# Flow control of the transposed-adjacency PSUM banks in the graph-attention aggregation loop, moved from a separate free-bank semaphore to the mask-completion count

A Trainium2 kernel in raw Bass, reviewed for correctness before it was run.

## The reference

~~~python
import numpy as np
import jax
import jax.numpy as jnp
def _softmax(x, axis=-1):
    return jax.nn.softmax(x, axis=axis)
def _gelu(x):
    return jax.nn.gelu(x, approximate=True)
def _silu(x):
    return jax.nn.silu(x)
def _sigmoid(x):
    return jax.nn.sigmoid(x)
def _layernorm(x, axis=-1, eps=1e-05):
    m = jnp.mean(x, axis=axis, keepdims=True)
    v = jnp.var(x, axis=axis, keepdims=True)
    return (x - m) / jnp.sqrt(v + eps)
def _scatter_add(tgt, idx, src, axis=0):
    return tgt.at[idx].add(src)
def _segment_sum(src, seg, n):
    return jax.ops.segment_sum(src, seg, n)
kernel_name = 'mk_adj_ffn_d1_adj_r2_eef210'
def setup_inputs(seed: int=0):
    np.random.seed(seed)
    _w = jnp.asarray
    def _rec_inputs():
        import jax
        import jax.numpy as jnp
        _gk = jax.random.key(seed)
        x = -0.0005207 + 1.001 * jax.random.normal(jax.random.fold_in(_gk, 1), (4096, 128), jnp.float32)
        _a = jax.random.bernoulli(jax.random.fold_in(_gk, 2), 0.000976562, (4096, 4096))
        _a = jnp.logical_or(_a, jnp.swapaxes(_a, -1, -2))
        _a = jnp.logical_or(_a, jnp.eye(4096, dtype=bool))
        _af = _a.astype(jnp.float32)
        adj = _af
        return (x, adj)
    x, adj = _rec_inputs()
    def _L0_gnn_setup():
        import jax, jax.numpy as jnp
        import numpy as np
        N = 4096
        IN_DIM = 256
        HID = 128
        REL_DIM = 128
        key = jax.random.key(seed)
        ks = jax.random.split(key, 8)
        s = 1.0 / np.sqrt(IN_DIM)
        return {'relation': jax.random.normal(ks[0], (N, REL_DIM), dtype=jnp.float32), 'context': jax.random.normal(ks[1], (N, IN_DIM), dtype=jnp.float32), 'adj_tensor': jax.random.randint(ks[2], (N, N), 0, 2).astype(jnp.float32), 'W_common': jax.random.normal(ks[3], (HID, IN_DIM), dtype=jnp.float32) * s, 'w_left': jax.random.normal(ks[4], (HID,), dtype=jnp.float32) * (1.0 / np.sqrt(HID)), 'b_left': jax.random.normal(ks[5], (), dtype=jnp.float32) * 0.01, 'w_right': jax.random.normal(ks[6], (HID,), dtype=jnp.float32) * (1.0 / np.sqrt(HID)), 'b_right': jax.random.normal(ks[7], (), dtype=jnp.float32) * 0.01}
    _L0_gnn_all = _L0_gnn_setup()
    _L0_gnn_in = {k: v for k, v in _L0_gnn_all.items() if k in ('context', 'W_common', 'w_left', 'b_left', 'w_right', 'b_right')}
    del _L0_gnn_all
    def _L0_ffn_setup():
        import jax, jax.numpy as jnp
        import numpy as np
        TOP_K = 2
        LN_EPS = 1e-05
        key = jax.random.key(seed)
        ks = jax.random.split(key, 8)
        B, S, D, E, H = (16, 512, 128, 8, 512)
        x = jax.random.normal(ks[0], (B, S, D), dtype=jnp.float32)
        Wr = jax.random.normal(ks[1], (D, E), dtype=jnp.float32) * 0.1
        br = jnp.zeros((E,), dtype=jnp.float32)
        ln_g = jnp.ones((E, D), dtype=jnp.float32)
        ln_b = jnp.zeros((E, D), dtype=jnp.float32)
        W1 = jax.random.normal(ks[2], (E, D, H), dtype=jnp.float32) * (1.0 / np.sqrt(D))
        b1 = jnp.zeros((E, H), dtype=jnp.float32)
        W2 = jax.random.normal(ks[3], (E, H, D), dtype=jnp.float32) * (1.0 / np.sqrt(H))
        b2 = jnp.zeros((E, D), dtype=jnp.float32)
        return {'x': x, 'Wr': Wr, 'br': br, 'ln_g': ln_g, 'ln_b': ln_b, 'W1': W1, 'b1': b1, 'W2': W2, 'b2': b2}
    _L0_ffn_all = _L0_ffn_setup()
    _L0_ffn_in = {k: v for k, v in _L0_ffn_all.items() if k in ('Wr', 'br', 'ln_g', 'ln_b', 'W1', 'b1', 'W2', 'b2')}
    del _L0_ffn_all
    return {'x': x, 'adj': adj, 'L0_gnn_context': _L0_gnn_in['context'], 'L0_gnn_W_common': _L0_gnn_in['W_common'], 'L0_gnn_w_left': _L0_gnn_in['w_left'], 'L0_gnn_b_left': _L0_gnn_in['b_left'], 'L0_gnn_w_right': _L0_gnn_in['w_right'], 'L0_gnn_b_right': _L0_gnn_in['b_right'], 'L0_ffn_Wr': _L0_ffn_in['Wr'], 'L0_ffn_br': _L0_ffn_in['br'], 'L0_ffn_ln_g': _L0_ffn_in['ln_g'], 'L0_ffn_ln_b': _L0_ffn_in['ln_b'], 'L0_ffn_W1': _L0_ffn_in['W1'], 'L0_ffn_b1': _L0_ffn_in['b1'], 'L0_ffn_W2': _L0_ffn_in['W2'], 'L0_ffn_b2': _L0_ffn_in['b2']}
def reference(x, adj, L0_gnn_context, L0_gnn_W_common, L0_gnn_w_left, L0_gnn_b_left, L0_gnn_w_right, L0_gnn_b_right, L0_ffn_Wr, L0_ffn_br, L0_ffn_ln_g, L0_ffn_ln_b, L0_ffn_W1, L0_ffn_b1, L0_ffn_W2, L0_ffn_b2):
    import jax
    import jax.numpy as jnp
    def _L0_gnn_ref(relation, context, adj_tensor, W_common, w_left, b_left, w_right, b_right):
        import jax, jax.numpy as jnp
        import numpy as np
        N = 4096
        IN_DIM = 256
        HID = 128
        REL_DIM = 128
        in_fts = context @ W_common.T
        left = in_fts @ w_left + b_left
        right = in_fts @ w_right + b_right
        logits = left[:, None] + right[None, :]
        logits = jnp.where(logits >= 0, logits, 0.2 * logits)
        logits = jnp.where(adj_tensor <= 0.0, -jnp.inf, logits)
        coefs = jax.nn.softmax(logits, axis=-1)
        x = coefs @ relation
        return jax.nn.relu(x)
    def _L0_ffn_ref(x, Wr, br, ln_g, ln_b, W1, b1, W2, b2):
        import jax, jax.numpy as jnp
        import numpy as np
        TOP_K = 2
        LN_EPS = 1e-05
        B, S, D = x.shape
        N = B * S
        xt = x.reshape(N, D)
        logits = xt @ Wr + br
        probs = jax.nn.softmax(logits, axis=-1)
        top_p, top_idx = jax.lax.top_k(probs, TOP_K)
        weights = top_p / top_p.sum(axis=-1, keepdims=True)
        mu = xt.mean(axis=-1, keepdims=True)
        var = ((xt - mu) ** 2).mean(axis=-1, keepdims=True)
        xn = (xt - mu) * jax.lax.rsqrt(var + LN_EPS)
        xe = xn[None, :, :] * ln_g[:, None, :] + ln_b[:, None, :]
        h = jax.nn.gelu(jnp.einsum('end,edh->enh', xe, W1) + b1[:, None, :], approximate=False)
        y = jnp.einsum('enh,ehd->end', h, W2) + b2[:, None, :]
        y_tok = jnp.transpose(y, (1, 0, 2))
        sel = jnp.take_along_axis(y_tok, top_idx[:, :, None], axis=1)
        out = (weights[:, :, None] * sel).sum(axis=1)
        return out.reshape(B, S, D)
    x = x + _L0_gnn_ref(_layernorm(x, axis=-1), L0_gnn_context, adj, L0_gnn_W_common, L0_gnn_w_left, L0_gnn_b_left, L0_gnn_w_right, L0_gnn_b_right)
    x = x + _L0_ffn_ref(_layernorm(x, axis=-1)[None], L0_ffn_Wr, L0_ffn_br, L0_ffn_ln_g, L0_ffn_ln_b, L0_ffn_W1, L0_ffn_b1, L0_ffn_W2, L0_ffn_b2)[0]
    return x
_drawn_inputs = setup_inputs
def setup_inputs(seed=0):
    import zlib
    import numpy as np
    out = dict(_drawn_inputs(seed))
    spreads = {'L0_ffn_br': (0.0, 0.1),
     'L0_ffn_ln_g': (1.0, 0.2),
     'L0_ffn_ln_b': (0.0, 0.1),
     'L0_ffn_b1': (0.0, 0.1),
     'L0_ffn_b2': (0.0, 0.1)}
    factors = {}
    for name, (base, spread) in spreads.items():
        noise = np.random.default_rng([zlib.crc32(name.encode()), seed]).standard_normal(out[name].shape)
        drawn = base * np.exp(spread * noise) if base else spread * noise
        out[name] = jnp.asarray(drawn.astype(out[name].dtype))
    for name, factor in factors.items():
        out[name] = (out[name] * factor).astype(out[name].dtype)
    return out
~~~

## The kernel before

This version deadlocked:

~~~text
DeadlockException: Deadlock detected!
simulate(): machine quiescent with 30 timeline(s) still parked — deadlock:
  core 0 I-1690: parked on DeviceAcquire { device: Engine { engine: PE, component: WAIT_STAGE }, role: OTHER, parts: DeviceParts { mask: 65535, mode: 0 } }
  core 0 I-1690: parked on SemWait { wait: SyncWait { sync_type: semaphore, id: 135, ant_name: Some("tr_free"), wait_mode: sem_ge_reg, wait_value: None, wait_reg: Some("PE_tmp_1687") }, receive_overhead_ns: 29 }
  core 0 I-1691: parked on DeviceAcquire { device: Engine { engine: PE, component: WAIT_STAGE }, role: OTHER, parts: DeviceParts { mask: 65535, mode: 0 } }
  core 0 I-1692: parked on DeviceAcquire { device: Engine { engine: PE, component: WAIT_STAGE }, role: OTHER, parts: DeviceParts { mask: 65535, mode: 0 } }
  core 0 I-1693: parked on DeviceAcquire { device: Engine { engine: PE, component: WAIT_STAGE }, role: OTHER, parts: DeviceParts { mask: 65535, mode: 0 } }
  core 0 I-1695: parked on DeviceAcquire { device: Engine { engine: PE, component: WAIT_STAGE }, role: OTHER, parts: DeviceParts { mask: 65535, mode: 0 } }
  core 0 I-1696: parked on DeviceAcquire { device: Engine { engine: PE, component: WAIT_STAGE }, role: OTHER, parts: DeviceParts { mask: 65535, mode: 0 } }
  core 0 I-1697: parked on DeviceAcquire { device: Engine { engine: PE, component: WAIT_STAGE }, role: OTHER, parts: DeviceParts { mask: 65535, mode: 0 } }
[cut]
~~~

~~~python
import concourse.bass as bass
from concourse import mybir
from contextlib import ExitStack
FP32 = mybir.dt.float32
U32 = mybir.dt.uint32
ALU = mybir.AluOpType
ACT = mybir.ActivationFunctionType
AX_X = mybir.AxisListType.X
P = 128
N = 4096
D = 128
T = N // P
KC = 256 // P
IT = 4
G = T // IT
GI = IT * P
JC = 512
C = N // JC
JB = JC // P
RING = 4
NB = N // P
E = 8
H = 512
HB = H // P
DA = D + 1
SLOPE = 0.2
EPS = 1e-5
class Count:
    def __init__(self, engine, sem):
        self.engine, self.sem, self.base, self.n = engine, sem, 0, 0
    def __call__(self, instruction):
        instruction.then_inc(self.sem, 1)
        self.n += 1
        self.wait()
    def mark(self, instruction):
        instruction.then_inc(self.sem, 1)
        self.n += 1
    def wait(self):
        self.engine.wait_ge(self.sem, self.base + self.n)
    def enter(self, i, per_step):
        self.outside, self.per_step = self.base + self.n, per_step
        self.base, self.n = self.outside + i * per_step, 0
    def leave(self, steps):
        assert self.n == self.per_step, (self.n, self.per_step)
        self.base, self.n = self.outside + steps * self.per_step, 0
def build(nc, x, adj, context, W_common, w_left, b_left, w_right, b_right,
          Wr, br, ln_g, ln_b, W1, b1, W2, b2, out):
    ctx = ExitStack()
    with ctx:
        def sb(name, shape, dt=FP32):
            return ctx.enter_context(nc.sbuf_tensor(name, shape, dt))
        def sem(name):
            return ctx.enter_context(nc.semaphore(name))
        ring = sb("adj_ring", [P, RING, IT, JC])
        xt = sb("x_rows", [P, T, D])
        xh = sb("x_norm_aug", [P, T, DA])
        xn = sb("tokens_norm", [P, T, D])
        beta_row = sb("beta_row", [P, N])
        wide = sb("wide", [P, 2 * E * H])
        ctx_sb = wide[:, :].rearrange("p (t k) -> p t k", t=T)
        w1 = wide[:, 0:E * H].rearrange("p (e h) -> p e h", e=E)
        w2 = wide[:, E * H:2 * E * H].rearrange("p (e k d) -> p e k d", e=E, k=HB)
        b1_row = sb("b1_row", [P, E, H])
        b2_row = sb("b2_row", [P, E, D])
        gagg = sb("graph_sums", [P, T, DA])
        wbuf = sb("w_buf", [P, 4, GI])
        pbuf = sb("p_buf", [P, 4, GI])
        ident = sb("ident", [P, P])
        ones = sb("ones", [P, P])
        diag = sb("diag", [P, IT, P])
        wc_sb = sb("w_common", [P, KC * P])
        wlr = sb("w_left_right", [P, 2])
        wck = sb("w_folded", [P, KC, 2])
        blr = sb("b_left_right", [P, 2])
        ctxT = sb("context_T", [P, 2, IT, P])
        lr = sb("left_right", [P, T, 2])
        rmax = sb("r_max", [P, 4])
        uv = sb("u_v", [P, 2, T])
        beta = sb("beta", [P, T])
        stats = sb("stats", [P, T, 6])
        ms = sb("mean_scratch", [P, 6, T])
        half = sb("minus_half", [P, T])
        wr_sb = sb("w_router", [P, E])
        br_row = sb("br_row", [P, E])
        iota8 = sb("iota8", [P, E])
        y1 = sb("y1", [P, IT, D])
        yT = sb("yT", [P, GI])
        lg = sb("logits", [P, IT, E])
        top = sb("top", [P, IT, 8])
        topi = sb("topi", [P, IT, 8], U32)
        topf = sb("topf", [P, IT, 8])
        gw = sb("gate_w", [P, IT, 2])
        gs = sb("gate_s", [P, 4, IT, E])
        gates = sb("gates", [P, T, E])
        rden = sb("rden", [P, IT])
        hold = sb("hold", [P, 1])
        gcol = sb("ln_g_col", [P, E])
        bcol = sb("ln_b_col", [P, E])
        xs = sb("token_tile", [P, 2, D])
        xT = sb("token_tile_T", [P, 2, P])
        hb = ring[:, 0, 0:2]
        hg = ring[:, 1, 0:2]
        hT = ring[:, 2, 0:2]
        yb = sb("y_biased", [P, 2, D])
        gt = sb("gate_tile", [P, 2, E])
        yo = sb("y_out", [P, 2, D])
        ps = ctx.enter_context(nc.psum_tensor("psum", [P, 8, 512], FP32))
        ld_small, ld_ctx, ld_x, ld_w, ld_bias = (sem(s) for s in ("ld_small", "ld_ctx", "ld_x", "ld_w", "ld_bias"))
        adj_ld = [sem(f"adj_loaded{i}") for i in range(RING)]
        adj_used = sem("adj_used")
        consts = sem("consts_ready")
        dve_own, act_own, pool_own = sem("dve_own"), sem("act_own"), sem("pool_own")
        folded, folded_sb = sem("folded"), sem("folded_sb")
        ctxT_ps, ctxT_sb, ctxT_used = sem("ctxT_ps"), sem("ctxT_sb"), sem("ctxT_used")
        lr_ps, rowmax, allmax, u_ready, bexp_in, bexp = (sem(s) for s in ("lr_ps", "rowmax", "allmax", "u_ready", "beta_in", "beta_ready"))
        diag_ready, brow_ps, brow_sb = sem("diag_ready"), sem("brow_ps"), sem("brow_sb")
        var_ready, rstd_ready, xh_ready = sem("var_ready"), sem("rstd_ready"), sem("xh_ready")
        lnb_ps, bias_ready = sem("lnb_ps"), sem("bias_ready")
        turned, masked, tr_free, p_free = sem("adj_turned"), sem("masked"), sem("tr_free"), sem("p_free")
        sums_done, sums_free, sums_saved = sem("sums_done"), sem("sums_free"), sem("sums_saved")
        y_ready, yT_ps, yT_sb, lg_ps, lg_in, lg_exp = (sem(s) for s in ("y_ready", "yT_ps", "yT_sb", "lg_ps", "lg_in", "lg_exp"))
        routed = sem("routed")
        xs_ready, xs_turned, xT_sb, xT_used = sem("xs_ready"), sem("xs_turned"), sem("xT_sb"), sem("xT_used")
        h_ps, h_bias, h_gelu, h_turned, hT_sb, y_ps, y_taken = (sem(s) for s in ("h_ps", "h_bias", "h_gelu", "h_turned", "hT_sb", "y_ps", "y_taken"))
        tile_done, stored = sem("tile_done"), sem("stored")
        adj_v = adj.rearrange("(g i p) (c j) -> g c p i j", p=P, i=IT, j=JC)
        out_v = out.rearrange("(t p) d -> t p d", p=P)
        block = ctx.enter_context(nc.Block())
        @block.sync
        def _(sp):
            def load(g, c):
                sp.dma_start(ring[:, c % RING], adj_v[g, c]).then_inc(adj_ld[c % RING], 16)
            sp.dma_start(wlr[:, 0:1], w_left.rearrange("(h o) -> h o", o=1)).then_inc(ld_small, 16)
            sp.dma_start(wlr[:, 1:2], w_right.rearrange("(h o) -> h o", o=1)).then_inc(ld_small, 16)
            sp.dma_start(wc_sb[:], W_common).then_inc(ld_small, 16)
            for col, b in ((0, b_left), (1, b_right)):
                sp.dma_start(blr[:, col:col + 1], b.rearrange("(a o) -> a o", a=1).broadcast_to([P, 1])).then_inc(ld_small, 16)
            sp.dma_start(ctx_sb, context.rearrange("(t p) k -> p t k", p=P)).then_inc(ld_ctx, 16)
            sp.dma_start(xt[:], x.rearrange("(t p) d -> p t d", p=P)).then_inc(ld_x, 16)
            for c in range(RING):
                load(0, c)
            sp.wait_ge(ctxT_ps, T // 2)
            sp.dma_start(w1, W1.rearrange("e d h -> d e h")).then_inc(ld_w, 16)
            sp.dma_start(w2, W2.rearrange("e (k p) d -> p e k d", p=P)).then_inc(ld_w, 16)
            with sp.Fori(0, G - 1) as g:
                for c in range(C):
                    sp.wait_ge(turned, g * NB + (c + 1) * JB)
                    load(g + (1 if c >= C - RING else 0), (c + RING) % C)
            for c in range(C - RING):
                sp.wait_ge(turned, (G - 1) * NB + (c + 1) * JB)
                load(G - 1, c + RING)
            with sp.Fori(0, T // 2) as h:
                for k in range(2):
                    sp.wait_ge(tile_done, 2 * h + (k + 1))
                    sp.dma_start(out_v[2 * h + k], yo[:, k]).then_inc(stored, 16)
            sp.wait_ge(stored, 16 * T + 32)
        @block.gpsimd
        def _(pool):
            own = Count(pool, pool_own)
            own(nc.gpsimd.memset(ones[:], 1.0))
            nc.gpsimd.affine_select(out=ident[:], in_=ones[:], compare_op=ALU.is_equal, fill=0.0, base=0,
                                    pattern=[[-1, P]], channel_multiplier=1).then_inc(consts, 1)
            nc.gpsimd.memset(half[:], -0.5).then_inc(consts, 1)
            nc.gpsimd.iota(iota8[:], pattern=[[1, E]], base=0, channel_multiplier=0,
                           allow_small_or_imprecise_dtypes=True).then_inc(consts, 1)
            own(nc.gpsimd.memset(xh[:, :, D:DA], 1.0))
            nc.gpsimd.memset(pbuf[:, 0, 0:1], 0.0).then_inc(p_free, 4)
            nc.gpsimd.memset(pbuf[:, 0, 1:2], 0.0).then_inc(tr_free, 3)
            nc.gpsimd.memset(pbuf[:, 0, 2:3], 0.0).then_inc(sums_free, 1)
            nc.gpsimd.memset(pbuf[:, 0, 3:4], 0.0).then_inc(stored, 32)
            pool.dma_start(wr_sb[:], Wr).then_inc(ld_bias, 16)
            with nc.allow_non_contiguous_dma(reason="1024 elements each"):
                pool.dma_start(gcol[:], ln_g.rearrange("e d -> d e")).then_inc(ld_bias, 16)
                pool.dma_start(bcol[:], ln_b.rearrange("e d -> d e")).then_inc(ld_bias, 16)
            pool.dma_start(br_row[:], br.rearrange("(a e) -> a e", a=1).broadcast_to([P, E])).then_inc(ld_bias, 16)
            pool.dma_start(b2_row[:].rearrange("p e d -> p (e d)"),
                           b2.rearrange("(a e) d -> a (e d)", a=1).broadcast_to([P, E * D])).then_inc(ld_bias, 16)
            pool.dma_start(b1_row[:].rearrange("p e h -> p (e h)"),
                           b1.rearrange("(a e) h -> a (e h)", a=1).broadcast_to([P, E * H])).then_inc(ld_bias, 16)
            pool.wait_ge(var_ready, 1)
            pool.wait_ge(consts, 2)
            nc.gpsimd.tensor_tensor(ms[:, 5, :], ms[:, 4, :], half[:], ALU.pow).then_inc(rstd_ready, 1)
            pool.wait_ge(rowmax, 1)
            nc.gpsimd.partition_all_reduce(rmax[:, 1:2], rmax[:, 0:1], P, bass.bass_isa.ReduceOp.max).then_inc(allmax, 1)
            with pool.Fori(0, G) as g:
                for k in range(2):
                    pool.wait_ge(var_ready, 2 * g + (k + 2))
                    nc.gpsimd.tensor_tensor(ms[:, 5, 0:IT], ms[:, 4, 0:IT], half[:, 0:IT], ALU.pow).then_inc(rstd_ready, 1)
            pool.wait_ge(routed, G)
            for k in range(2):
                nc.gpsimd.tensor_copy(gt[:, k], gates[:, k]).then_inc(xs_ready, 1)
                nc.gpsimd.tensor_copy(xs[:, k], xn[:, k]).then_inc(xs_ready, 1)
            with pool.Fori(0, T // 2 - 1) as h:
                for k in range(2):
                    pool.wait_ge(tile_done, 2 * h + (k + 1))
                    nc.gpsimd.tensor_copy(gt[:, k], gates[:, 2 * h + (k + 2)]).then_inc(xs_ready, 1)
                    nc.gpsimd.tensor_copy(xs[:, k], xn[:, 2 * h + (k + 2)]).then_inc(xs_ready, 1)
        @block.scalar
        def _(act):
            own = Count(act, act_own)
            for n in range(T // 2):
                act.wait_ge(ctxT_ps, n + 1)
                if n >= 2:
                    act.wait_ge(ctxT_used, n - 1)
                nc.scalar.activation(ctxT[:, n % 2].rearrange("p a b -> p (a b)"), ps[:, 5 + n % 2], ACT.Copy).then_inc(ctxT_sb, 1)
            act.wait_ge(allmax, 2)
            nc.scalar.activation(uv[:, 0], lr[:, :, 1], ACT.Exp, bias=rmax[:, 2:3]).then_inc(u_ready, 1)
            nc.scalar.activation(uv[:, 1], lr[:, :, 1], ACT.Exp, bias=rmax[:, 3:4], scale=SLOPE).then_inc(u_ready, 1)
            act.wait_ge(bexp_in, 1)
            nc.scalar.activation(beta[:], ms[:, 0, :], ACT.Exp, scale=SLOPE - 1.0).then_inc(bexp, 1)
            for g in range(G):
                act.wait_ge(brow_ps, g + 1)
                nc.scalar.activation(beta_row[:, g * GI:(g + 1) * GI], ps[:, 5 + g % 2], ACT.Copy).then_inc(brow_sb, 1)
            with act.Fori(0, G) as g:
                act.wait_ge(p_free, g * NB + (NB + 4))
                nc.scalar.activation(gagg[:, bass.ds(IT * g, IT)].rearrange("p (a b) d -> p a (b d)", a=2),
                                     ps[:, 0:2, 0:2 * DA], ACT.Copy).then_inc(sums_free, 1)
            act.wait_ge(sums_free, G + 1)
            nc.scalar.activation(rden[0:1, 0:1], ones[0:1, 0:1], ACT.Copy).then_inc(sums_saved, 1)
            with act.Fori(0, G) as g:
                act.wait_ge(yT_ps, g + 1)
                nc.scalar.activation(yT[:], ps[:, 5], ACT.Copy).then_inc(yT_sb, 1)
                act.wait_ge(lg_in, g + 1)
                nc.scalar.activation(lg[:].rearrange("p a e -> p (a e)"), gs[:, 0].rearrange("p a e -> p (a e)"), ACT.Exp).then_inc(lg_exp, 1)
            with act.Fori(0, T // 2) as h:
                for k in range(2):
                    act.wait_ge(xs_turned, 2 * h + (k + 1))
                    nc.scalar.activation(xT[:, k], ps[:, 7, 0:P], ACT.Copy).then_inc(xT_sb, 1)
                    for e in range(E):
                        s = (2 * h + k) * E + e
                        act.wait_ge(h_bias, s + 1)
                        nc.scalar.activation(hg[:, e % 2], hb[:, e % 2], ACT.Gelu).then_inc(h_gelu, 1)
        @block.vector
        def _(dve):
            own = Count(dve, dve_own)
            def centre(n):
                v = [stats[:, 0:n, k] for k in range(6)]
                m = [ms[:, k, 0:n] for k in range(6)]
                own.mark(nc.vector.tensor_tensor(m[0], v[1], v[4], ALU.add))
                own.mark(nc.vector.tensor_tensor(m[1], v[1], v[4], ALU.subtract))
                own(nc.vector.tensor_tensor(m[2], v[2], v[5], ALU.add))
                own.mark(nc.vector.tensor_scalar(m[3], m[0], 0.5, None, ALU.mult))
                own(nc.vector.tensor_tensor(m[5], m[1], m[1], ALU.mult))
                own(nc.vector.scalar_tensor_tensor(m[0], m[5], D / 4.0, m[2], ALU.mult, ALU.add))
                nc.vector.tensor_scalar(m[4], m[0], 1.0 / D, EPS, ALU.mult, ALU.add).then_inc(var_ready, 1)
            dve.wait_ge(ld_x, 16)
            for t in range(T):
                own.mark(nc.vector.bn_stats(stats[:, t], xt[:, t]))
            own.wait()
            centre(T)
            dve.wait_ge(rstd_ready, 1)
            for t in range(T):
                own.mark(nc.vector.tensor_scalar(xh[:, t, 0:D], xt[:, t], ms[:, 3, t:t + 1], ms[:, 5, t:t + 1],
                                                 ALU.subtract, ALU.mult))
            own.wait()
            dve.wait_ge(folded, 1)
            nc.vector.tensor_copy(wck[:].rearrange("p k o -> p (k o)"), ps[:, 7, 0:2 * KC]).then_inc(folded_sb, 1)
            dve.wait_ge(ctxT_used, T // 2)
            dve.wait_ge(ld_small, 5 * 16)
            for o in range(2):
                own.mark(nc.vector.tensor_scalar(lr[:, :, o], ps[:, 7, 2 * KC:2 * KC + 2 * T].rearrange("p (t o) -> p o t", o=2)[:, o],
                                                 blr[:, o:o + 1], None, ALU.add))
            own.wait()
            nc.vector.reduce_max(rmax[:, 0:1], lr[:, :, 1], AX_X).then_inc(rowmax, 1)
            dve.wait_ge(allmax, 1)
            own.mark(nc.vector.tensor_scalar(rmax[:, 2:3], rmax[:, 1:2], -1.0, None, ALU.mult))
            nc.vector.tensor_scalar(rmax[:, 3:4], rmax[:, 1:2], -SLOPE, None, ALU.mult).then_inc(allmax, 1)
            nc.vector.tensor_scalar(ms[:, 0, :], lr[:, :, 0], rmax[:, 1:2], 0.0, ALU.add, ALU.max).then_inc(bexp_in, 1)
            dve.wait_ge(bexp, 1)
            dve.wait_ge(consts, 1)
            for g in range(G):
                if g:
                    dve.wait_ge(brow_ps, g)
                for i in range(IT):
                    last = nc.vector.tensor_scalar(diag[:, i], ident[:], beta[:, g * IT + i:g * IT + i + 1], None, ALU.mult)
                    last.then_inc(diag_ready, 1)
            dve.wait_ge(u_ready, 2)
            dve.wait_ge(brow_sb, G)
            with dve.Fori(0, G) as g:
                own.enter(g, NB)
                def weigh(b):
                    own.mark(nc.vector.tensor_scalar(wbuf[:, b % 4], beta_row[:, bass.ds(g * GI, GI)],
                                                     uv[:, 1, b:b + 1], uv[:, 0, b:b + 1], ALU.mult, ALU.max))
                weigh(0)
                for b in range(NB):
                    dve.wait_ge(dve_own, own.base + (b + 1))
                    if b + 1 < NB:
                        if b >= 3:
                            dve.wait_ge(masked, g * NB + (b - 2))
                        weigh(b + 1)
                    dve.wait_ge(turned, g * NB + (b + 1))
                    dve.wait_ge(p_free, g * NB + (b + 1))
                    nc.vector.scalar_tensor_tensor(pbuf[:, b % 4], ps[:, 2 + b % 3], 0.0, wbuf[:, b % 4],
                                                   ALU.is_gt, ALU.mult).then_inc(masked, 1)
                dve.wait_ge(masked, g * NB + NB)
                own.leave(G)
            dve.wait_ge(sums_saved, 1)
            dve.wait_ge(ld_bias, 6 * 16)
            with dve.Fori(0, G) as g:
                own.enter(g, 49)
                rows = bass.ds(IT * g, IT)
                own(nc.vector.reciprocal(rden[:], gagg[:, rows, D]))
                own(nc.vector.tensor_tensor(y1[:], gagg[:, rows, 0:D], rden[:].unsqueeze(2).broadcast_to([P, IT, D]), ALU.mult))
                own(nc.vector.scalar_tensor_tensor(xt[:, rows], y1[:], 0.0, xt[:, rows], ALU.max, ALU.add))
                nc.vector.memset(hold[:], 0.0)
                for i in range(IT):
                    own.mark(nc.vector.bn_stats(stats[:, i], xt[:, IT * g + i]))
                own.wait()
                centre(IT)
                dve.wait_ge(rstd_ready, 2 * g + 2)
                for i in range(IT):
                    own.mark(nc.vector.tensor_scalar(y1[:, i], xt[:, IT * g + i], ms[:, 3, i:i + 1], ms[:, 5, i:i + 1],
                                                     ALU.subtract, ALU.mult))
                own.wait()
                nc.vector.tensor_copy(rden[:, 0:1], ones[:, 0:1]).then_inc(y_ready, 1)
                nc.vector.memset(hold[:], 0.0)
                for i in range(IT):
                    own.mark(nc.vector.bn_stats(stats[:, i], y1[:, i]))
                own.wait()
                centre(IT)
                dve.wait_ge(rstd_ready, 2 * g + 3)
                for i in range(IT):
                    own.mark(nc.vector.tensor_scalar(xn[:, IT * g + i], y1[:, i], ms[:, 3, i:i + 1], ms[:, 5, i:i + 1],
                                                     ALU.subtract, ALU.mult))
                dve.wait_ge(lg_ps, g + 1)
                own(nc.vector.tensor_tensor(lg[:], ps[:, 6, 0:IT * E].rearrange("p (i e) -> p i e", i=IT),
                                            br_row[:].unsqueeze(1).broadcast_to([P, IT, E]), ALU.add))
                own(nc.vector.tensor_reduce(rden[:], lg[:], AX_X, ALU.max))
                nc.vector.tensor_tensor(gs[:, 0], lg[:], rden[:].unsqueeze(2).broadcast_to([P, IT, E]), ALU.subtract).then_inc(lg_in, 1)
                dve.wait_ge(lg_exp, g + 1)
                nc.vector.memset(hold[:], 0.0)
                for i in range(IT):
                    own.mark(nc.vector.max(top[:, i], lg[:, i]))
                own.wait()
                nc.vector.memset(hold[:], 0.0)
                for i in range(IT):
                    own.mark(nc.vector.max_index(topi[:, i], top[:, i], lg[:, i]))
                own.mark(nc.vector.tensor_tensor(rden[:], top[:, :, 0], top[:, :, 1], ALU.add))
                own.wait()
                own.mark(nc.vector.tensor_copy(topf[:], topi[:]))
                own(nc.vector.reciprocal(rden[:], rden[:]))
                own(nc.vector.tensor_tensor(gw[:], top[:, :, 0:2], rden[:].unsqueeze(2).broadcast_to([P, IT, 2]), ALU.mult))
                for k in range(2):
                    own(nc.vector.tensor_tensor(gs[:, k + 1], iota8[:].unsqueeze(1).broadcast_to([P, IT, E]),
                                                topf[:, :, k].unsqueeze(2).broadcast_to([P, IT, E]), ALU.is_equal))
                    own(nc.vector.tensor_tensor(gs[:, k + 1], gs[:, k + 1],
                                                gw[:, :, k].unsqueeze(2).broadcast_to([P, IT, E]), ALU.mult))
                nc.vector.tensor_tensor(gates[:, rows], gs[:, 1], gs[:, 2], ALU.add).then_inc(routed, 1)
                own.leave(G)
            for e in range(E):
                dve.wait_ge(lnb_ps, e + 1)
                own(nc.vector.tensor_tensor(b1_row[:, e], ps[:, 5 + e % 2], b1_row[:, e], ALU.add))
                nc.vector.tensor_scalar(w1[:, e], w1[:, e], gcol[:, e:e + 1], None, ALU.mult).then_inc(bias_ready, 1)
            with dve.Fori(0, T // 2) as h:
                own.enter(h, 2 * E * 2)
                for k in range(2):
                    t = 2 * h + k
                    for e in range(E):
                        s = t * E + e
                        dve.wait_ge(h_ps, s + 1)
                        nc.vector.tensor_tensor(hb[:, e % 2], ps[:, e % 2], b1_row[:, e], ALU.add).then_inc(h_bias, 1)
                        dve.wait_ge(h_turned, s + 1)
                        nc.vector.tensor_copy(hT[:, e % 2], ps[:, 2 + e % 2]).then_inc(hT_sb, 1)
                        dve.wait_ge(y_ps, s + 1)
                        ins = nc.vector.tensor_tensor(yb[:, e % 2], ps[:, 4 + e % 2, 0:D], b2_row[:, e], ALU.add)
                        own(ins)
                        src = xt[:, t] if e == 0 else yo[:, k]
                        if e == 0:
                            dve.wait_ge(xs_ready, 2 * t + 2)
                            dve.wait_ge(stored, 16 * t + 16)
                        last = nc.vector.scalar_tensor_tensor(yo[:, k], yb[:, e % 2], gt[:, k, e:e + 1], src, ALU.mult, ALU.add)
                        own(last)
                    nc.vector.tensor_copy(rden[:, 0:1], ones[:, 0:1]).then_inc(tile_done, 1)
                own.leave(T // 2)
        @block.tensor
        def _(pe):
            pe.wait_ge(ld_small, 5 * 16)
            for k in range(KC):
                last = nc.tensor.matmul(ps[:, 7, 2 * k:2 * k + 2], wc_sb[:, k * P:(k + 1) * P], wlr[:], start=True, stop=True)
            last.then_inc(folded, 1)
            pe.wait_ge(folded_sb, 1)
            pe.wait_ge(consts, 1)
            pe.wait_ge(ld_ctx, 16)
            def context_dot(n):
                pe.wait_ge(ctxT_sb, n + 1)
                for i in range(2):
                    for k in range(KC):
                        last = nc.tensor.matmul(ps[:, 7, 2 * KC + 2 * (2 * n + i):2 * KC + 2 * (2 * n + i) + 2],
                                                ctxT[:, n % 2, 2 * i + k], wck[:, k], start=(k == 0), stop=(k == KC - 1))
                last.then_inc(ctxT_used, 1)
            for n in range(T // 2):
                if n >= 2:
                    pe.wait_ge(ctxT_sb, n - 1)
                for i in range(2):
                    for k in range(KC):
                        last = nc.tensor.transpose(ps[:, 5 + n % 2, (2 * i + k) * P:(2 * i + k + 1) * P],
                                                   ctx_sb[:, 2 * n + i, k * P:(k + 1) * P], ident[:])
                last.then_inc(ctxT_ps, 1)
                if n:
                    context_dot(n - 1)
            context_dot(T // 2 - 1)
            for g in range(G):
                pe.wait_ge(diag_ready, IT * (g + 1))
                if g >= 2:
                    pe.wait_ge(brow_sb, g - 1)
                nc.tensor.matmul(ps[:, 5 + g % 2], ones[:], diag[:].rearrange("p a b -> p (a b)"), start=True, stop=True).then_inc(brow_ps, 1)
            def turn(g, b, at):
                c = b // JB
                if b % JB == 0:
                    pe.wait_ge(adj_ld[c % RING], 16 * (g * (C // RING) + (c // RING + 1)))
                pe.wait_ge(tr_free, at)
                for i in range(IT):
                    last = nc.tensor.transpose(ps[:, 2 + b % 3, i * P:(i + 1) * P],
                                               ring[:, c % RING, i, (b % JB) * P:(b % JB + 1) * P], ident[:])
                last.then_inc(turned, 1)
            def add_up(g, b):
                pe.wait_ge(masked, g * NB + (b + 1))
                if b == 0:
                    pe.wait_ge(sums_free, g + 1)
                for i in range(IT):
                    at = ps[:, i // 2, (i % 2) * DA:(i % 2 + 1) * DA]
                    last = nc.tensor.matmul(at, pbuf[:, b % 4, i * P:(i + 1) * P], xh[:, b],
                                            start=(b == 0 and i % 2 == 0), stop=(b == NB - 1), skip_group_check=True)
                last.then_inc(p_free, 1)
            pe.wait_ge(rstd_ready, 1)
            pe.wait_ge(pool_own, 2)
            pe.wait_ge(brow_sb, G)
            with pe.Fori(0, G) as g:
                for b in range(2):
                    turn(g, b, g * NB + (b + 1) if True else 0)
                for b in range(NB):
                    if b + 2 < NB:
                        turn(g, b + 2, g * NB + (b + 3))
                    add_up(g, b)
            with pe.Fori(0, G) as g:
                pe.wait_ge(y_ready, g + 1)
                for i in range(IT):
                    last = nc.tensor.transpose(ps[:, 5, i * P:(i + 1) * P], y1[:, i], ident[:])
                last.then_inc(yT_ps, 1)
                pe.wait_ge(yT_sb, g + 1)
                for i in range(IT):
                    last = nc.tensor.matmul(ps[:, 6, i * E:(i + 1) * E], yT[:, i * P:(i + 1) * P], wr_sb[:], start=True, stop=True)
                last.then_inc(lg_ps, 1)
            pe.wait_ge(ld_w, 32)
            pe.wait_ge(routed, G)
            for e in range(E):
                if e >= 2:
                    pe.wait_ge(bias_ready, e - 1)
                nc.tensor.matmul(ps[:, 5 + e % 2], bcol[:, e:e + 1].broadcast_to([P, P]), w1[:, e], start=True, stop=True).then_inc(lnb_ps, 1)
            pe.wait_ge(bias_ready, E)
            with pe.Fori(0, T // 2) as h:
                for k in range(2):
                    t = 2 * h + k
                    pe.wait_ge(xs_ready, 2 * t + 2)
                    nc.tensor.transpose(ps[:, 7, 0:P], xs[:, k], ident[:]).then_inc(xs_turned, 1)
                    pe.wait_ge(xT_sb, t + 1)
                    for e in range(E):
                        s = t * E + e
                        nc.tensor.matmul(ps[:, e % 2], xT[:, k], w1[:, e], start=True, stop=True).then_inc(h_ps, 1)
                        pe.wait_ge(h_gelu, s + 1)
                        for j in range(HB):
                            last = nc.tensor.transpose(ps[:, 2 + e % 2, j * P:(j + 1) * P], hg[:, e % 2, j * P:(j + 1) * P], ident[:])
                        last.then_inc(h_turned, 1)
                        pe.wait_ge(hT_sb, s + 1)
                        for j in range(HB):
                            last = nc.tensor.matmul(ps[:, 4 + e % 2, 0:D], hT[:, e % 2, j * P:(j + 1) * P], w2[:, e, j],
                                                    start=(j == 0), stop=(j == HB - 1))
                        last.then_inc(y_ps, 1)
_INS = ['x', 'adj', 'L0_gnn_context', 'L0_gnn_W_common', 'L0_gnn_w_left', 'L0_gnn_b_left', 'L0_gnn_w_right',
        'L0_gnn_b_right', 'L0_ffn_Wr', 'L0_ffn_br', 'L0_ffn_ln_g', 'L0_ffn_ln_b', 'L0_ffn_W1', 'L0_ffn_b1',
        'L0_ffn_W2', 'L0_ffn_b2']
def kernel(**inputs):
    import numpy as np
    import concourse.bacc as bacc
    from concourse.bass_utils import run_bass_kernel_spmd
    nc = bacc.Bacc("TRN2", target_bir_lowering=False, num_devices=1)
    arrays, args = {}, []
    for name in _INS:
        a = np.ascontiguousarray(inputs[name])
        if a.ndim == 0:
            a = a.reshape(1)
        arrays[f"in_{name}"] = a
        args.append(nc.dram_tensor(f"in_{name}", a.shape, mybir.dt.from_np(a.dtype), kind="ExternalInput").ap())
    args.append(nc.dram_tensor("out", (N, D), FP32, kind="ExternalOutput").ap())
    build(nc, *args)
    r = run_bass_kernel_spmd(nc, [arrays], core_ids=[0])
    return r.results[0]["out"]
~~~

## The change

The aggregation loop turns adjacency blocks into three PSUM banks on the tensor engine, masks them against the attention weights on the vector engine, and sums them back on the tensor engine. The change drops `tr_free` and lets the masking instruction's own semaphore, `masked`, say when a bank may be refilled. `masked` is seeded with `TB = 3`, one credit per bank, and every other wait on it is shifted by the same amount. The expert, routing and store phases stay as they were.

~~~diff
--- before.py
+++ after.py
@@ -18,8 +18,9 @@
 C = N // JC
 JB = JC // P
 RING = 4
 NB = N // P
+TB = 3
 E = 8
 H = 512
 HB = H // P
 DA = D + 1
@@ -115,9 +116,9 @@
         lr_ps, rowmax, allmax, u_ready, bexp_in, bexp = (sem(s) for s in ("lr_ps", "rowmax", "allmax", "u_ready", "beta_in", "beta_ready"))
         diag_ready, brow_ps, brow_sb = sem("diag_ready"), sem("brow_ps"), sem("brow_sb")
         var_ready, rstd_ready, xh_ready = sem("var_ready"), sem("rstd_ready"), sem("xh_ready")
         lnb_ps, bias_ready = sem("lnb_ps"), sem("bias_ready")
-        turned, masked, tr_free, p_free = sem("adj_turned"), sem("masked"), sem("tr_free"), sem("p_free")
+        turned, masked, p_free = sem("adj_turned"), sem("masked"), sem("p_free")
         sums_done, sums_free, sums_saved = sem("sums_done"), sem("sums_free"), sem("sums_saved")
         y_ready, yT_ps, yT_sb, lg_ps, lg_in, lg_exp = (sem(s) for s in ("y_ready", "yT_ps", "yT_sb", "lg_ps", "lg_in", "lg_exp"))
         routed = sem("routed")
         xs_ready, xs_turned, xT_sb, xT_used = sem("xs_ready"), sem("xs_turned"), sem("xT_sb"), sem("xT_used")
@@ -164,9 +165,9 @@
             nc.gpsimd.iota(iota8[:], pattern=[[1, E]], base=0, channel_multiplier=0,
                            allow_small_or_imprecise_dtypes=True).then_inc(consts, 1)
             own(nc.gpsimd.memset(xh[:, :, D:DA], 1.0))
             nc.gpsimd.memset(pbuf[:, 0, 0:1], 0.0).then_inc(p_free, 4)
-            nc.gpsimd.memset(pbuf[:, 0, 1:2], 0.0).then_inc(tr_free, 3)
+            nc.gpsimd.memset(pbuf[:, 0, 1:2], 0.0).then_inc(masked, TB)
             nc.gpsimd.memset(pbuf[:, 0, 2:3], 0.0).then_inc(sums_free, 1)
             nc.gpsimd.memset(pbuf[:, 0, 3:4], 0.0).then_inc(stored, 32)
             pool.dma_start(wr_sb[:], Wr).then_inc(ld_bias, 16)
             with nc.allow_non_contiguous_dma(reason="1024 elements each"):
@@ -284,16 +285,15 @@
                 weigh(0)
                 for b in range(NB):
                     dve.wait_ge(dve_own, own.base + (b + 1))
                     if b + 1 < NB:
-                        if b >= 3:
-                            dve.wait_ge(masked, g * NB + (b - 2))
+                        dve.wait_ge(masked, g * NB + (b + TB - 2))
                         weigh(b + 1)
                     dve.wait_ge(turned, g * NB + (b + 1))
                     dve.wait_ge(p_free, g * NB + (b + 1))
-                    nc.vector.scalar_tensor_tensor(pbuf[:, b % 4], ps[:, 2 + b % 3], 0.0, wbuf[:, b % 4],
+                    nc.vector.scalar_tensor_tensor(pbuf[:, b % 4], ps[:, 2 + b % TB], 0.0, wbuf[:, b % 4],
                                                    ALU.is_gt, ALU.mult).then_inc(masked, 1)
-                dve.wait_ge(masked, g * NB + NB)
+                dve.wait_ge(masked, g * NB + (NB + TB))
                 own.leave(G)
             dve.wait_ge(sums_saved, 1)
             dve.wait_ge(ld_bias, 6 * 16)
             with dve.Fori(0, G) as g:
@@ -403,19 +403,19 @@
                 pe.wait_ge(diag_ready, IT * (g + 1))
                 if g >= 2:
                     pe.wait_ge(brow_sb, g - 1)
                 nc.tensor.matmul(ps[:, 5 + g % 2], ones[:], diag[:].rearrange("p a b -> p (a b)"), start=True, stop=True).then_inc(brow_ps, 1)
-            def turn(g, b, at):
+            def turn(g, b):
                 c = b // JB
                 if b % JB == 0:
                     pe.wait_ge(adj_ld[c % RING], 16 * (g * (C // RING) + (c // RING + 1)))
-                pe.wait_ge(tr_free, at)
-                for i in range(IT):
-                    last = nc.tensor.transpose(ps[:, 2 + b % 3, i * P:(i + 1) * P],
+                pe.wait_ge(masked, g * NB + (b + 1))
+                for i in range(IT):
+                    last = nc.tensor.transpose(ps[:, 2 + b % TB, i * P:(i + 1) * P],
                                                ring[:, c % RING, i, (b % JB) * P:(b % JB + 1) * P], ident[:])
                 last.then_inc(turned, 1)
             def add_up(g, b):
-                pe.wait_ge(masked, g * NB + (b + 1))
+                pe.wait_ge(masked, g * NB + (b + 1 + TB))
                 if b == 0:
                     pe.wait_ge(sums_free, g + 1)
                 for i in range(IT):
                     at = ps[:, i // 2, (i % 2) * DA:(i % 2 + 1) * DA]
@@ -426,12 +426,12 @@
             pe.wait_ge(pool_own, 2)
             pe.wait_ge(brow_sb, G)
             with pe.Fori(0, G) as g:
                 for b in range(2):
-                    turn(g, b, g * NB + (b + 1) if True else 0)
+                    turn(g, b)
                 for b in range(NB):
                     if b + 2 < NB:
-                        turn(g, b + 2, g * NB + (b + 3))
+                        turn(g, b + 2)
                     add_up(g, b)
             with pe.Fori(0, G) as g:
                 pe.wait_ge(y_ready, g + 1)
                 for i in range(IT):
~~~

## The check

The check is the build for the chip, then a run in the instruction-level simulator with its race detector on. The run must end, and the outputs must be finite and agree with the reference within bounds. The ways it can end:

A. it passes
B. a data race: two accesses to the same memory (SBUF, PSUM or DRAM) that nothing orders, a PSUM bank conflict among them
C. a semaphore race: a wait that different increments can meet, or an increment or clear that is not ordered with a wait and can change what the wait sees
D. deadlock or hang: instructions wait on each other for ever, whether the build finds the cycle, the simulator stops, or the run times out
E. NaN or inf turns up in an output or on the way
F. wrong values: finite, but they differ from the reference by more than the check allows
G. a read of memory that was never written or still holds another tile's data, or an access out of bounds
H. the build refuses the kernel: no space, an operand or instruction that the hardware rules do not allow, or a check of the builder such as low-precision accumulation
I. the chip stops the program with an error

## The review, before the run

**`masked`, the changed semaphore.** The Pool seed of 3 comes first. PE's first `turn` needs `masked >= 1`, and DVE's first masking instruction needs `turned >= 1`, so every DVE increment follows the seed. After n maskings the value is 3+n.
- `turn(g, b)` waits for `g*NB + b+1`, so maskings through b-3 are done. That was the last user of bank `2 + b % TB`.
- 32 % 3 = 2, so the rotation breaks between groups. Block 30 uses bank 2, and so does block 0 of the next group, whose own wait only covers block 29. PE has already run `add_up(g, 31)`, which waits for `g*NB + 35`, so all 32 maskings are finished. Safe.
- `add_up(g, b)` waits for `b+1+TB`, so masking b is done.
- `weigh(b+1)` waits for `b+TB-2`, so masking b-3 is done. That was the last reader of `wbuf[(b+1) % 4]`. The group-end wait is 35.

**Deadlock.** PE runs turn 0, 1, 2, add 0, turn 3, add 1, and so on. Turn b+2 needs masking b-1, which add b-1 has already awaited. Masking b needs `p_free >= g*NB+b+1`, meaning add b-4. There is no cycle.

**Other aggregation buffers.**
- `pbuf`: 4 slots, seed 4; 32 % 4 = 0, so the rotation holds across groups.
- Adjacency ring: one semaphore per slot. A reload waits for the slot's four turns, and the counts 16·(2g + c//4 + 1) match.
- Banks 0–1: ACT waits for `p_free` 32g+36, and PE waits for `sums_free` g+1. The single `start` per bank lets the second column group overwrite cleared bits.

**Routing phase, now reachable.**
- The 49 marks per trip add up: 3+4+6+4+4+6+4+2+4+4+1+2+1+4.
- `var_ready` and `rstd_ready` run 1, then 2g+2 and 2g+3.
- `y1`, `yT`, banks 5 and 6, and `lg` each have a closing wait.
- The weight ratio and the second layer norm match the reference.

**Expert phase.**
- `xs_ready` totals 64 = 2·31+2.
- PE, ACT and DVE are chained per expert, so `hb`, `hg`, `hT` and banks 0–5 and 7 are ordered.
- The mark count is 32 per trip.
- `w1` and `b1_row` are closed by `bias_ready`.

**Least trusted place: `stored` and `yo`.** `yo` has two slots, but both stores increment one semaphore:
`sp.dma_start(out_v[2 * h + k], yo[:, k]).then_inc(stored, 16)`.
DVE reuses a slot after `dve.wait_ge(stored, 16 * t + 16)`, with a seed of 32.

At t=0 and t=1 the seed alone meets the waits of 16 and 32. At t=2 the wait is 48, which is the seed plus one store. By then `tile_done` is 2, so SP may have issued store 0 from `yo[:, 0]` and store 1 from `yo[:, 1]`. SP waits only for `tile_done` between them, and nothing makes store 0 finish before store 1 starts. Either store's 16, or a mixture of both, brings the count to 48, yet the wait is meant to prove store 0. The same holds for every later t.

The Trainium skill's page "DMA: Bandwidth & Descriptors" says completion is not first-in-first-out per issuing engine. It asks for one semaphore per in-flight slot, which the adjacency ring has and `stored` lacks. In simulated time store 0 should land long before tile 1 ends, so values would probably be right. A detector that goes by ordering should still object. The older version stopped in the first aggregation group and never reached this line.

A pass remains plausible if the simulator orders DMAs of one queue.

**Numerics and build.** All fp32 but the index tile `topi`, which is uint32. The exponent split is bounded by the row maximum, and self-loops keep the denominator positive. Near-ties in top-2 are a small risk. The older version built, and no new kind of instruction appears.

A 0.36, B 0.06, C 0.46, D 0.02, E 0.02, F 0.05, G 0.01, H 0.01, I 0.01

Forecast: C

## The result

The version failed with a semaphore race.

~~~text
SemaphoreRace: DVE (I-2399) waits for semaphore $158 stored >= 48, which can be met by SP (I-165) (incremented it to 48) and also by SP (I-173) (incremented it to 64): on hardware the wait may pass after either.
~~~

## The repair

A later version passed the same check. Against the failing version:

~~~diff
--- before.py
+++ after.py
@@ -123,7 +123,7 @@
         routed = sem("routed")
         xs_ready, xs_turned, xT_sb, xT_used = sem("xs_ready"), sem("xs_turned"), sem("xT_sb"), sem("xT_used")
         h_ps, h_bias, h_gelu, h_turned, hT_sb, y_ps, y_taken = (sem(s) for s in ("h_ps", "h_bias", "h_gelu", "h_turned", "hT_sb", "y_ps", "y_taken"))
-        tile_done, stored = sem("tile_done"), sem("stored")
+        tile_done, stored = sem("tile_done"), [sem(f"stored{k}") for k in range(2)]
         adj_v = adj.rearrange("(g i p) (c j) -> g c p i j", p=P, i=IT, j=JC)
         out_v = out.rearrange("(t p) d -> t p d", p=P)
         block = ctx.enter_context(nc.Block())
@@ -153,8 +153,9 @@
             with sp.Fori(0, T // 2) as h:
                 for k in range(2):
                     sp.wait_ge(tile_done, 2 * h + (k + 1))
-                    sp.dma_start(out_v[2 * h + k], yo[:, k]).then_inc(stored, 16)
-            sp.wait_ge(stored, 16 * T + 32)
+                    sp.dma_start(out_v[2 * h + k], yo[:, k]).then_inc(stored[k], 16)
+            for k in range(2):
+                sp.wait_ge(stored[k], 16 * (T // 2))
         @block.gpsimd
         def _(pool):
             own = Count(pool, pool_own)
@@ -168,7 +169,6 @@
             nc.gpsimd.memset(pbuf[:, 0, 0:1], 0.0).then_inc(p_free, 4)
             nc.gpsimd.memset(pbuf[:, 0, 1:2], 0.0).then_inc(masked, TB)
             nc.gpsimd.memset(pbuf[:, 0, 2:3], 0.0).then_inc(sums_free, 1)
-            nc.gpsimd.memset(pbuf[:, 0, 3:4], 0.0).then_inc(stored, 32)
             pool.dma_start(wr_sb[:], Wr).then_inc(ld_bias, 16)
             with nc.allow_non_contiguous_dma(reason="1024 elements each"):
                 pool.dma_start(gcol[:], ln_g.rearrange("e d -> d e")).then_inc(ld_bias, 16)
@@ -367,7 +367,7 @@
                         src = xt[:, t] if e == 0 else yo[:, k]
                         if e == 0:
                             dve.wait_ge(xs_ready, 2 * t + 2)
-                            dve.wait_ge(stored, 16 * t + 16)
+                            dve.wait_ge(stored[k], 16 * h)
                         last = nc.vector.scalar_tensor_tensor(yo[:, k], yb[:, e % 2], gt[:, k, e:e + 1], src, ALU.mult, ALU.add)
                         own(last)
                     nc.vector.tensor_copy(rden[:, 0:1], ones[:, 0:1]).then_inc(tile_done, 1)
~~~

## Which parts matter

Each of these was run through the same check:

- only the part of the repair at lines 171 to 171 (from `nc.gpsimd.memset(pbuf[:, 0, 3:4], 0.0).then_inc(stored, 32)`) of the failing version: deadlocked ("DeadlockException: Deadlock detected! / simulate(): machine quiescent with 34 timeline(s) still parked — deadlock: /   core 0 I-2139: parked on DeviceAcquire { device: Engine { engine: PE, component: WAIT_STAGE }, role: OTHER, parts: DeviceParts { mask: 65535, mode: 0 } }")

## Why

The two output slots `yo[:, 0]` and `yo[:, 1]` report their stores on one semaphore:

`sp.dma_start(out_v[2 * h + k], yo[:, k]).then_inc(stored, 16)`

The vector engine takes a slot again after `dve.wait_ge(stored, 16 * t + 16)`. Pool seeds the count with 32.

The numbers give the message directly. At t = 0 and t = 1 the waits are for 16 and 32, which the seed alone meets. At t = 2 (h = 1, k = 0) the wait is for 48, meant to prove that store 0 has finished with `yo[:, 0]`.

By then DVE has raised `tile_done` to 2, so SP may have issued both store 0 and store 1. SP waits only for `tile_done` between them, never for store 0 to complete. Counted in program order, store 0 takes `stored` from 32 to 48 and store 1 from 48 to 64. Those are the two increments the tool names, I-165 and I-173. If store 1's increments arrive first, or the two mix, the count reaches 48 while store 0 is unfinished.

The same arithmetic holds up to t = 31. The wait counts the seed plus t-1 stores, while t stores may have been issued.

These lines are not in the change under review. The earlier version had them too, but stopped in the aggregation loop: nothing but the seed of 3 ever raised `tr_free`, so the fourth `turn` could not start. The new `masked` counts let the run go on to the tile loop. The repair leaves them untouched, and that version passes.

The repair gives each slot its own semaphore, increments `stored[k]`, and waits with `dve.wait_ge(stored[k], 16 * h)`. In trip h, exactly h earlier stores have used slot k, so 16·h is everything issued on that semaphore. The next store on it needs `tile_done >= 2h + k + 1`, which DVE raises only after this wait. Each store was therefore issued after the previous one on its semaphore had been waited for. No second increment can meet the wait, so the ordering is cured and not merely hidden.

The final wait becomes 16·16 = 256 on each slot, in place of 544 on the shared count.

Deleting the seed goes with the new wait, whose first value is 0. The run of that deletion alone shows it is no cure. In code order, DVE's wait for `stored >= 16` at t = 0 comes before tile 0's `tile_done` increment. SP's store 0 comes after SP's wait for that increment. DVE then waits for a store that SP cannot issue until DVE moves on. The one printed line of that deadlock shows PE parked and does not name `stored`, so this reading rests on the code.

The declaration, increment, DVE wait and final wait were not run apart from one another. They belong together, since `stored` becomes a list, and the old seed line could not stand beside it. No run shows whether one semaphore with an SP wait for each store would also pass.

## On a chip

Yes, in principle: DVE could overwrite a `yo` slot while its store is still reading it, and wrong rows would reach the output. The Trainium skill's page "DMA: Bandwidth & Descriptors" reports this kind of early pass on trn2 when two DMAs in flight share a semaphore. No chip run of this kernel is shown, and store 0 has the whole of tile 1 in which to finish, so the harm may be rare.

## The review in hindsight

The forecast was right in letter and place. The deciding step was the count at t = 2: "the wait is 48, which is the seed plus one store. By then `tile_done` is 2, so SP may have issued store 0 from `yo[:, 0]` and store 1 from `yo[:, 1]`." The tool then named the same wait value and two SP increments, to 48 and 64.

It got there by going past the changed lines. The review closed `masked` with numbers, then read the phases that the earlier deadlock had kept from running.

The remaining hedge was "A pass remains plausible if the simulator orders DMAs of one queue." The result settles that: the checker did not accept issue order from SP as completion order. The skill rule the review had just cited pointed the same way, so 0.36 for a pass was generous.

## What to carry to other kernels

When a change clears a deadlock, read the code after the old stopping point as if it were new, because the run that deadlocked did not check it in full. For every wait on a DMA semaphore, count the increments that may already have been issued by then. If that total exceeds the waited value, check whether another transfer can meet the wait in place of the one it is meant to prove; the repair here gave each in-flight slot its own semaphore. A seed and the waits that count it must be changed together: removing only the seed here turned the race into a deadlock.
